# A change to a kernel

A Trainium2 kernel in Tile. Each change is traced through the code before it is run; then its result is given, and at the end why.

## The inputs

From the reference program:

~~~python
kernel_name = 'mk_seq_preln_d1_jaxref_r4_f59a8b'
~~~

The reference program's inputs, by name, type and shape:

~~~text
L0_attn_inputs: float32 [2, 1024, 1024]
L0_attn_conv_w: float32 [3, 1024, 768]
L0_attn_conv_b: float32 [768]
L0_attn_wq: float32 [256, 16, 64]
L0_attn_bq: float32 [16, 64]
L0_attn_wk: float32 [256, 16, 64]
L0_attn_bk: float32 [16, 64]
L0_attn_wv: float32 [256, 16, 64]
L0_attn_bv: float32 [16, 64]
L0_attn_wo: float32 [16, 64, 256]
L0_attn_bo: float32 [256]
L0_attn_proj_w: float32 [256, 1024]
L0_attn_proj_b: float32 [1024]
L0_ffn_W_base: float32 [1024, 1024]
L0_ffn_b_base: float32 [1024]
L0_ffn_lora_A: float32 [16, 8, 1024]
L0_ffn_lora_B: float32 [16, 1024, 8]
L0_ffn_router_W: float32 [16, 1024]
L0_ffn_router_b: float32 [16]
L0_ffn_domain_prior: float32 [16]
L0_ffn_active: int32 [4]
~~~

## The kernel

This version passes the check below.

~~~python
from contextlib import ExitStack
import concourse.bass as bass
import concourse.tile as tile
from concourse import mybir
from concourse.bass import ds, ts
from concourse.masks import make_identity
from concourse._compat import with_exitstack
F32 = mybir.dt.float32
FR = mybir.dt.float32r
BF = mybir.dt.bfloat16
I32 = mybir.dt.int32
U32 = mybir.dt.uint32
AF = mybir.ActivationFunctionType
ALU = mybir.AluOpType
AX = mybir.AxisListType
PSUM = bass.MemoryType.PSUM
DRAM = bass.MemoryType.DRAM
P = 128
NEG_INF = -1e9
LN_EPS = 1e-5
PRIOR_EPS = 1e-12
LORA_SCALING = 2.0
NV = 6
MV = (1 / 4, -1 / 6, -1 / 6, 1 / 24, 1 / 24, 1.0)
SLOT = {0: 0, 5: 1, 1: 2, 2: 3, 3: 4, 4: 5}
@with_exitstack
def preln_block_kernel(
    ctx: ExitStack,
    tc: tile.TileContext,
    x: bass.AP,
    conv_w: bass.AP,
    wq: bass.AP,
    wk: bass.AP,
    wv: bass.AP,
    wo: bass.AP,
    proj_w: bass.AP,
    proj_b: bass.AP,
    biases: bass.AP,
    w_base: bass.AP,
    b_base: bass.AP,
    lora_a: bass.AP,
    lora_b: bass.AP,
    active: bass.AP,
    causal: bass.AP,
    out: bass.AP,
):
    nc = tc.nc
    N, L, D = x.shape
    C = conv_w.shape[2]
    NDC = D // P
    NCC = C // P
    W, HD = wq.shape
    NWC = W // P
    NHP = HD // P
    DH = 64
    O = w_base.shape[1]
    EA = active.shape[1]
    R = 8
    E = lora_b.shape[0] // R
    RA = R + 1
    ZC = EA * RA
    J = L // 4
    JN = N * J
    TC = 512
    JC = TC // 4
    NB = TC // P
    NCHUNK = N * L // TC
    SCALE = 1.0 / 8.0
    xf = x.rearrange("n l d -> (n l) d")
    of = out.rearrange("n l d -> (n l) d")
    const = ctx.enter_context(tc.tile_pool(name="const", bufs=1))
    small = ctx.enter_context(tc.tile_pool(name="small", bufs=4))
    dram = ctx.enter_context(tc.tile_pool(name="dram", bufs=1, space=DRAM))
    identr = const.tile([P, P], FR, name="identr")
    ident = identr.bitcast(F32)
    mhalf = const.tile([P, 1], F32, name="mhalf")
    nc.gpsimd.memset(mhalf, -0.5)
    peps = const.tile([P, 1], F32, name="peps")
    nc.gpsimd.memset(peps, PRIOR_EPS)
    mask = const.tile([P, P], F32, name="mask")
    bia = const.tile([P, 32], F32, name="bia")
    bq8 = const.tile([P, NHP], F32, name="bq8")
    asel = const.tile([P, EA, NDC * RA + 2], F32, name="asel")
    lbias = const.tile([P, EA], F32, name="lbias")
    mdr = [dram.tile([NCHUNK, P, NV, JC], F32, name=f"mdr{c}") for c in range(NCC)]
    ohd = [dram.tile([NWC, P, 2, TC], F32, name=f"ohd{ch}") for ch in range(NCHUNK)]
    bg = ctx.enter_context(tc.tile_pool(name="bg", bufs=1))
    t2p = ctx.enter_context(tc.tile_pool(name="t2p", bufs=6))
    t4p = ctx.enter_context(tc.tile_pool(name="t4p", bufs=12))
    A4 = NHP + 3
    BIG = max(NDC * N * (2 * J + 1), 2 * NWC * 2 * HD, 4 * 2 * (ZC + O))
    def big(name, shape, dt):
        n = 1
        for k in shape:
            n *= k
        return bg.tile([P, BIG], dt, tag="big", name=name)[:, :n]
    def t2(name):
        return t2p.tile([P, TC], F32, tag="t2", name=name)
    eye = t2("eye")[:, :P]
    make_identity(nc, eye)
    nc.vector.tensor_copy(identr, eye)
    def t4(name, shape, dt=FR):
        return t4p.tile([P, *shape], dt, tag="t4", name=name)
    def split(hi, lo, src, on_pool=False):
        nc.scalar.copy(hi, src)
        eng = nc.gpsimd if on_pool else nc.vector
        return eng.tensor_tensor(lo, src, hi, ALU.subtract)
    def rstd_of(var, n):
        ve = small.tile([P, 1], F32, tag="lnve", name=f"lnve_{n}")
        nc.gpsimd.tensor_scalar(ve, var, LN_EPS, None, ALU.add)
        rs = small.tile([P, 1], F32, tag="lnrs", name=f"lnrs_{n}")
        nc.gpsimd.tensor_tensor(rs, ve, mhalf, ALU.pow)
        return rs
    def stats(src, n):
        st = small.tile([P, 2, 6], F32, tag="lnst", name=f"lnst_{n}")
        for h in range(2):
            nc.vector.bn_stats(st[:, h, :], src[:, ts(h, D // 2)])
        mv = small.tile([P, 2], F32, tag="lnmv", name=f"lnmv_{n}")
        nc.vector.bn_aggr(mv, st.rearrange("p a b -> p (a b)"))
        return mv
    def layernorm(dst, src, n):
        mv = stats(src, n)
        rs = rstd_of(mv[:, 1:2], n)
        nc.vector.tensor_scalar(dst, src, mv[:, 0:1], rs, ALU.subtract, ALU.mult)
    def three(ps, l, r, first, last):
        for i, (a, b) in enumerate(((0, 0), (0, 1), (1, 0))):
            nc.tensor.matmul(ps, l[a], r[b], start=first and i == 0, stop=last and i == 2)
    def wrap_index(dst, src, shape, tag):
        ng = small.tile(shape, I32, tag=tag, name=tag)
        nc.vector.tensor_scalar(ng, src, 0, E, ALU.is_lt, ALU.mult)
        nc.vector.tensor_tensor(dst, src, ng, ALU.add)
        nc.vector.tensor_scalar(dst, dst, 0, E - 1, ALU.max, ALU.min)
    ER = EA * R
    ZK = 3 * ER + 2
    bb = const.tile([P, O], FR, name="bb")
    idx_b = const.tile([3 * ER, 1], I32, name="idx_b")
    row = const.tile([P, 1], I32, name="row")
    row_r = const.tile([P, 1], I32, name="row_r")
    def gather_experts():
        act_a = const.tile([P, EA], I32, name="act_a")
        nc.sync.dma_start(act_a, active.to_broadcast([P, EA]))
        act_b = const.tile([3 * ER, 1], I32, name="act_b")
        for i in range(3):
            nc.sync.dma_start(
                act_b[ts(i, ER), :],
                active.rearrange("o e -> e o")[:, :, None].to_broadcast([EA, R, 1]),
            )
        nc.gpsimd.iota(row, pattern=[[0, 1]], base=0, channel_multiplier=1)
        nc.vector.tensor_scalar(row_r, row, R - 1, None, ALU.bitwise_and)
        idx_a = const.tile([P, EA], I32, name="idx_a")
        wrap_index(idx_a, act_a, [P, EA], "nga")
        nc.vector.tensor_scalar(idx_a, idx_a, P, None, ALU.mult)
        nc.vector.tensor_tensor(idx_a, idx_a, row.to_broadcast([P, EA]), ALU.add)
        wrap_index(idx_b, act_b, [3 * ER, 1], "ngb")
        nc.vector.tensor_scalar(idx_b, idx_b, R, None, ALU.mult)
        nc.vector.tensor_tensor(idx_b, idx_b, row_r[: 3 * ER, :], ALU.add)
        for e in range(EA):
            nc.gpsimd.indirect_dma_start(
                out=asel[:, e, :],
                out_offset=None,
                in_=lora_a,
                in_offset=bass.IndirectOffsetOnAxis(ap=idx_a[:, e : e + 1].bitcast(U32), axis=0),
            )
        nc.scalar.activation(lbias, asel[:, :, NDC * RA + 1], AF.Ln, bias=peps)
        nc.vector.tensor_tensor(lbias, lbias, asel[:, :, NDC * RA], ALU.add)
    def load_bb():
        is_lo = const.tile([ZK, 1], F32, name="is_lo")
        nc.vector.memset(is_lo[: 2 * ER], 0.0)
        nc.vector.memset(is_lo[ts(2, ER)], 1.0)
        nc.vector.tensor_scalar(row_r[ds(3 * ER, 2)], row[ds(3 * ER, 2)], 1, None, ALU.bitwise_and)
        nc.vector.tensor_copy(is_lo[ds(3 * ER, 2)], row_r[ds(3 * ER, 2)])
        sign = const.tile([ZK, 1], F32, name="sign")
        nc.vector.tensor_scalar(sign, is_lo, -2.0, 1.0, ALU.mult, ALU.add)
        raw = t4("braw", (O,), F32)[:ZK]
        nc.gpsimd.indirect_dma_start(
            out=raw[: 3 * ER],
            out_offset=None,
            in_=lora_b,
            in_offset=bass.IndirectOffsetOnAxis(ap=idx_b[:, :].bitcast(U32), axis=0),
        )
        nc.sync.dma_start(raw[3 * ER :], b_base.to_broadcast([2, O]))
        hi = t4("bhi", (O,))[:ZK]
        nc.scalar.copy(hi, raw)
        nc.scalar.mul(hi, hi, sign)
        nc.vector.scalar_tensor_tensor(bb[:ZK], raw, is_lo, hi, ALU.mult, ALU.add)
    right = ctx.enter_context(ExitStack())
    xep = right.enter_context(tc.tile_pool(name="xep", bufs=1, side="right"))
    xo = big("xo", (N, NDC, 2 * J + 1), F32).rearrange("p (n c j) -> p c n j", c=NDC, n=N)
    xe = xep.tile([P, N, NDC, 2 * J + 1], F32, name="xe").rearrange("p n c j -> p c n j")
    for n in range(N):
        nc.gpsimd.memset(xo[:, :, n, 0:1].rearrange("p c x -> p (c x)"), 0.0)
        nc.gpsimd.memset(xe[:, :, n, J : J + 1].rearrange("p c x -> p (c x)"), 0.0)
    home = {3: (xo, 1), 1: (xo, J + 1), 0: (xe, 0), 2: (xe, J + 1)}
    ph1 = ctx.enter_context(ExitStack())
    t3p = ph1.enter_context(tc.tile_pool(name="t3p", bufs=23))
    ps_m = ph1.enter_context(tc.tile_pool(name="ps_m", bufs=6, space=PSUM))
    ps_t = ph1.enter_context(tc.tile_pool(name="ps_t", bufs=2, space=PSUM))
    def t3(name, dt=F32):
        return t3p.tile([P, C], dt, tag="t3", name=name)
    xg = x.rearrange("n (b p r) d -> n b r p d", p=P, r=4)
    xts = {}
    def load_x(r, n, b):
        xt = t4(f"xt_{n}_{b}_{r}", (D,), F32)
        nc.sync.dma_start(xt, xg[n, b, r])
        xts[r, n, b] = xt
    tiles = [
        (r, n, b) for rs in ((3, 1), (0, 2)) for n in range(N) for b in range(L // TC) for r in rs
    ]
    moments = {}
    def ln_stats(i):
        k = "%d_%d_%d" % tiles[i]
        mv = stats(xts[tiles[i]], k)
        rs = rstd_of(mv[:, 1:2], k)
        moments[i] = mv, rs
    def ln_scale(i):
        k = "%d_%d_%d" % tiles[i]
        xt = xts[tiles[i]]
        mv, rs = moments.pop(i)
        if 4 <= i < 8 or (i >= 8 and i % 2 == 0):
            nb = small.tile([P, 1], F32, tag="lnnb", name=f"lnnb_{k}")
            nc.gpsimd.tensor_scalar(nb, mv[:, 0:1], rs, -1.0, ALU.mult, ALU.mult)
            nc.scalar.activation(xt, xt, AF.Identity, bias=nb, scale=rs)
        else:
            nc.vector.tensor_scalar(xt, xt, mv[:, 0:1], rs, ALU.subtract, ALU.mult)
    def ln_transpose(i):
        r, n, b = tiles[i]
        k = f"{n}_{b}_{r}"
        xt = xts.pop(tiles[i])
        dst, off = home[r]
        for h in range(2):
            pt = ps_t.tile([P, 4, P], F32, tag="tr", name=f"tr_{k}_{h}")
            for c in range(4):
                nc.tensor.transpose(pt[:, c, :], xt[:, ts(4 * h + c, P)], ident)
            nc.scalar.copy(dst[:, ts(h, 4), n, ds(off + b * P, P)], pt)
    raws, us, ukeep, vkeep = {}, {}, {}, {}
    def load_g(v, dc):
        raws[v, dc] = []
        for k in {0: (0,), 5: (2,)}.get(v, (0, 1, 2)):
            g = t3(f"g_{v}_{dc}_{k}")
            nc.sync.dma_start(g, conv_w[k, ts(dc, P), :])
            raws[v, dc].append(g)
    def weights(v, dc):
        if v in (0, 5):
            (u,) = raws.pop((v, dc))
        elif v in (1, 3):
            g0, g1, g2 = raws.pop((v, dc))
            if v == 1:
                nc.gpsimd.tensor_tensor(g0, g0, g2, ALU.add)
                nc.vector.tensor_tensor(g2, g0, g1, ALU.subtract)
                nc.vector.tensor_tensor(g0, g0, g1, ALU.add)
            else:
                nc.scalar.mul(g2, g2, 4.0)
                nc.gpsimd.tensor_tensor(g0, g0, g2, ALU.add)
                nc.vector.scalar_tensor_tensor(g2, g1, -2.0, g0, ALU.mult, ALU.add)
                nc.vector.scalar_tensor_tensor(g0, g1, 2.0, g0, ALU.mult, ALU.add)
            u, ukeep[v + 1, dc] = g0, g2
        else:
            u = ukeep.pop((v, dc))
        hl = [t3(f"u{i}_{v}_{dc}", FR) for i in range(2)]
        split(hl[0], hl[1], u, v in (0, 2, 4, 5) and dc % 2 == 1)
        us[v, dc] = hl
    def parts(dc, n):
        o, e = xo[:, dc, n, :], xe[:, dc, n, :]
        return (
            o[:, :, 0:J], e[:, :, 0:J], o[:, :, ds(J + 1, J)],
            e[:, :, ds(J + 1, J)], o[:, :, 1 : J + 1], e[:, :, 1 : J + 1],
        )
    pairs = [(v, n, dc) for v in (0, 5) for n in range(N) for dc in range(0, NDC, 2)]
    begun, vts = {}, {}
    def begin(q):
        v, n, dc = pairs[q]
        i = 0 if v == 0 else 1
        d = parts(ds(dc, 2), n)
        a = t2(f"va_{q}").rearrange("p (c j) -> p c j", c=2)
        nc.vector.scalar_tensor_tensor(a, d[i + 2], -5.0, d[i + 4], ALU.mult, ALU.add)
        nc.vector.scalar_tensor_tensor(a, d[i], 4.0, a, ALU.mult, ALU.add)
        begun[q] = a
    def finish(q):
        vt = t4(f"v_{q}", (2, 2, J))
        ins = split(vt[:, 0], vt[:, 1], begun.pop(q))
        vts[q] = [[vt[:, i, c, :] for i in range(2)] for c in range(2)]
        return ins
    def values_of(v, dc):
        k = f"{v}_{dc}"
        def tmp(name):
            return t2(f"{name}_{k}").rearrange("p (n j) -> p n j", n=N)
        d = parts(dc, slice(None))
        if v in (1, 3):
            if dc % 2 == 0:
                vkeep[v + 1, dc // 2] = t4(f"vkeep_{v}_{dc}", (2, N, J), F32)
            kp = vkeep[v + 1, dc // 2][:, dc % 2]
            a, b = tmp("va"), tmp("vb")
            if v == 1:
                nc.vector.scalar_tensor_tensor(a, d[2], -4.0, d[4], ALU.mult, ALU.add)
                nc.vector.scalar_tensor_tensor(b, d[1], -4.0, d[3], ALU.mult, ALU.add)
                nc.gpsimd.tensor_tensor(kp, a, b, ALU.subtract)
                nc.vector.tensor_tensor(a, a, b, ALU.add)
            else:
                nc.gpsimd.tensor_tensor(a, d[4], d[2], ALU.subtract)
                nc.vector.tensor_tensor(b, d[3], d[1], ALU.subtract)
                nc.vector.scalar_tensor_tensor(kp, b, -2.0, a, ALU.mult, ALU.add)
                nc.vector.scalar_tensor_tensor(a, b, 2.0, a, ALU.mult, ALU.add)
        else:
            a = vkeep[v, dc // 2][:, dc % 2]
        vt = t4(f"v_{k}", (2, N, J))
        split(vt[:, 0], vt[:, 1], a)
        return [vt[:, i].rearrange("p n j -> p (n j)") for i in range(2)]
    def evacuate(v, c, pm):
        st = t2(f"m_{v}_{c}")
        if v == 1:
            nc.scalar.activation(st, pm, AF.Identity, bias=bia[:, 24 + c : 25 + c], scale=MV[v])
        else:
            nc.scalar.activation(st, pm, AF.Copy, scale=MV[v])
        nc.scalar.dma_start(
            mdr[c][:, :, SLOT[v], :].rearrange("h p j -> p h j"),
            st.rearrange("p (h j) -> p h j", h=NCHUNK),
        )
        return st
    def mm(pm, v, dc, c, vt, first, last):
        three(pm, [u[:, ts(c, P)] for u in us[v, dc]], vt, first, last)
    AHEAD = 4
    order = [(v, dc) for v in (1, 2, 3, 4) for dc in range(NDC)]
    made = {}
    def make(i):
        if i < len(order):
            v, dc = order[i]
            weights(v, dc)
            made[v, dc] = values_of(v, dc)
    def load_ahead(i):
        if i < len(order) and order[i][0] in (1, 3):
            load_g(*order[i])
    for t in tiles[:4]:
        load_x(*t)
    nc.gpsimd.dma_start(bia, biases)
    nc.scalar.mul(bq8, bia[:, 0:NHP], SCALE)
    for dc in range(4):
        load_g(0, dc)
        if dc % 2:
            load_x(*tiles[4 + dc // 2])
    for t in tiles[6:8]:
        load_x(*t)
    for dc in range(4, NDC):
        load_g(0, dc)
    for t in tiles[8:12]:
        load_x(*t)
    with tc.manual_schedule(engines={mybir.EngineType.DVE}):
        ln_stats(0)
        for i in range(4):
            if i < 3:
                ln_stats(i + 1)
            else:
                weights(0, 0)
            ln_scale(i)
            ln_transpose(i)
        ln_stats(4)
        begin(0)
        begin(1)
        first = finish(0)
    with tc.issue_after(first.ins):
        for q in range(-2, len(pairs)):
            if q + 2 < len(pairs):
                v, n, dc = pairs[q + 2]
                if n == 0:
                    for d in (dc, dc + 1):
                        if (v, d) not in us:
                            weights(v, d)
                if q + 2 > 1:
                    begin(q + 2)
                if q + 2 > 0:
                    finish(q + 2)
            t = q + 6
            if t < len(tiles):
                if t > 4:
                    ln_stats(t)
                ln_scale(t)
                ln_transpose(t)
            if q < 0:
                continue
            v, n, dc = pairs[q]
            if (n, dc) == (0, 0):
                pms = [ps_m.tile([P, JN], F32, tag="m", name=f"pm_{v}_{c}") for c in range(NCC)]
            for i in range(2):
                for c in range(NCC):
                    mm(
                        pms[c][:, ts(n, J)], v, dc + i, c, vts[q][i],
                        dc + i == 0, dc + i == NDC - 1,
                    )
            if q < 4:
                load_g(5, dc)
                load_g(5, dc + 1)
            elif q < 8:
                load_x(*tiles[12 + dc // 2])
            elif q < 12:
                load_ahead(dc // 2)
            else:
                make(dc // 2)
            if (n, dc) == (1, NDC - 2):
                for c in range(NCC):
                    evacuate(v, c, pms[c])
    for i in range(AHEAD + 1):
        load_ahead(AHEAD + i)
    for i, (v, dc) in enumerate(order[: 3 * NDC]):
        make(i + AHEAD)
        load_ahead(i + 2 * AHEAD + 1)
        if dc == 0:
            pms = [ps_m.tile([P, JN], F32, tag="m", name=f"pm_{v}_{c}") for c in range(NCC)]
        vt = made.pop((v, dc))
        for c in range(NCC):
            mm(pms[c], v, dc, c, vt, dc == 0, dc == NDC - 1)
        if dc == NDC - 1:
            for c in range(NCC):
                evacuate(v, c, pms[c])
    right.close()
    wrp = right.enter_context(tc.tile_pool(name="wrp", bufs=1, side="right", reuse_waits="tile"))
    wqk = big("wqk", (2, 2, NWC, HD), FR).rearrange("p (q h c f) -> p q h c f", q=2, h=2, c=NWC)
    WR = max(2 * NWC * HD, 2 * 2 * (ZC + O))
    def wr(tag, name):
        return wrp.tile([P, WR], FR, tag=tag, name=name)
    wvt = wr("wr0", "wvt")[:, : 2 * NWC * HD].rearrange("p (h c f) -> p h c f", h=2, c=NWC)
    wot = wr("wr1", "wot")[:, : 2 * NHP * W].rearrange("p (h c f) -> p h c f", h=2, c=NHP)
    def load_split(dst, src, n):
        k, f = dst.shape[2:]
        per = max(1, 512 // f)
        for i in range(0, k, per):
            for a in range(0, f, 512):
                w = min(f, 512)
                raw = t3(f"raw_{n}_{i}_{a}")[:, : per * w].rearrange("p (c f) -> p c f", c=per)
                nc.sync.dma_start(
                    raw, src.rearrange("(c p) f -> p c f", p=P)[:, ds(i, per), ds(a, w)]
                )
                split(dst[:, 0, ds(i, per), ds(a, w)], dst[:, 1, ds(i, per), ds(a, w)], raw)
    load_split(wqk[:, 0], wq, "wq")
    load_split(wqk[:, 1], wk, "wk")
    nc.sync.dma_start(mask, causal)
    gather_experts()
    pms = [ps_m.tile([P, JN], F32, tag="m", name=f"pm_4_{c}") for c in range(NCC)]
    for dc in range(NDC // 2):
        make(3 * NDC + dc + AHEAD)
        for c in range(NCC):
            mm(pms[c], 4, dc, c, made[4, dc], dc == 0, False)
    ys, ms = {}, {}
    def tokens(ch, c, pool_tile, last=None):
        k = f"{ch}_{c}"
        if (ch, c) not in ms:
            m = pool_tile(f"ml_{k}").rearrange("p (v j) -> p v j", v=NV)
            nv = NV - 1 if ch == 0 else NV
            nc.sync.dma_start(m[:, :nv], mdr[c][ch, :, :nv])
            ms[ch, c] = m
            if ch == 0:
                return
        m = ms.pop((ch, c))
        pq = t2(f"pq_{k}").rearrange("p (a b j) -> p a b j", a=2, b=2)
        if last is None:
            m1, m2 = m[:, 2:6:2, :], m[:, 3:6:2, :]
            nc.vector.tensor_tensor(pq[:, 0], m1, m2, ALU.add)
            nc.vector.tensor_tensor(pq[:, 1], m1, m2, ALU.subtract)
        else:
            nc.vector.tensor_tensor(pq[:, 0, 0], m[:, 2], m[:, 3], ALU.add)
            nc.vector.tensor_tensor(pq[:, 1, 0], m[:, 2], m[:, 3], ALU.subtract)
            nc.vector.tensor_tensor(pq[:, 0, 1], m[:, 4], last, ALU.add)
            nc.vector.tensor_tensor(pq[:, 1, 1], m[:, 4], last, ALU.subtract)
        y = t2(f"y_{k}").rearrange("p (b r j) -> p b r j", b=NB, r=4)
        def blk(ap):
            return ap.rearrange("p (b j) -> p b j", b=NB)
        p1, p2, q1, q2 = (blk(pq[:, i, j]) for i in range(2) for j in range(2))
        nc.vector.tensor_tensor(y[:, :, 0, :], p1, p2, ALU.add)
        nc.vector.scalar_tensor_tensor(y[:, :, 1, :], q2, 2.0, q1, ALU.mult, ALU.add)
        nc.vector.scalar_tensor_tensor(y[:, :, 2, :], p2, 4.0, p1, ALU.mult, ALU.add)
        nc.vector.scalar_tensor_tensor(y[:, :, 3, :], q2, 8.0, q1, ALU.mult, ALU.add)
        y03 = y[:, :, 0:4:3, :].rearrange("p b r j -> p r b j")
        nc.vector.tensor_tensor(
            y03, y03, m[:, 0:2, :].rearrange("p r (b j) -> p r b j", b=NB), ALU.add
        )
        yt = t4(f"yt_{k}", (2, TC))
        yf = y.rearrange("p b r j -> p (b r j)")
        split(yt[:, 0], yt[:, 1], yf)
        ys[ch, c] = yt
    for c in range(NCC):
        tokens(0, c, t3)
    load_split(wvt, wv, "wv")
    load_split(wot, wo, "wo")
    load_bb()
    for c in range(NCC):
        for dc in range(NDC // 2, NDC):
            mm(pms[c], 4, dc, c, made[4, dc], False, dc == NDC - 1)
        st = evacuate(4, c, pms[c])
        tokens(0, c, t3, st[:, :JC])
    ph1.close()
    ap_ = ctx.enter_context(tc.tile_pool(name="att", bufs=2, reuse_waits="tile"))
    ps_b = ctx.enter_context(tc.tile_pool(name="ps_b", bufs=4, space=PSUM, reuse_waits="tile"))
    ps_s = ctx.enter_context(tc.tile_pool(name="ps_s", bufs=4, space=PSUM, reuse_waits="tile"))
    def ml(name):
        return ap_.tile([P, NV * JC], F32, tag="ml", name=name)
    def a4(name, shape, dt=F32):
        return ap_.tile([P, *shape], dt, tag="a4", name=name, bufs=A4)
    vhs, ps, oTs = {}, {}, {}
    def values(ch, g):
        vh = ap_.tile([P, NB, 512], F32, tag="vh", name=f"vh_{ch}_{g}")
        for b in range(NB):
            pv = ps_b.tile([P, 512], F32, tag="mm", name=f"pv_{ch}_{g}_{b}")
            for wc in range(NWC):
                yt = ys[ch, 2 * NWC + wc]
                three(
                    pv,
                    [yt[:, i, ts(b, P)] for i in range(2)],
                    [wvt[:, i, wc, ts(g, 512)] for i in range(2)],
                    wc == 0, wc == NWC - 1,
                )
            if b % 2 == 0:
                nc.vector.tensor_copy(vh[:, b, :], pv)
            else:
                nc.scalar.copy(vh[:, b, :], pv)
        vhs[g] = vh
    def queries_keys(ch, hp):
        res = []
        for q, (b_ap, sc) in enumerate(((bq8, SCALE), (bia[:, NHP : 2 * NHP], 1.0))):
            pq = ps_b.tile([P, TC], F32, tag="mm", name=f"pq_{ch}_{hp}_{q}")
            for wc in range(NWC):
                yt = ys[ch, q * NWC + wc]
                three(
                    pq,
                    [wqk[:, q, i, wc, ts(hp, P)] for i in range(2)],
                    [yt[:, i] for i in range(2)],
                    wc == 0, wc == NWC - 1,
                )
            qh = t2(f"qk_{ch}_{hp}_{q}")
            nc.scalar.activation(qh, pq, AF.Identity, bias=b_ap[:, hp : hp + 1], scale=sc)
            res.append(qh)
        return res
    def scores(ch, hp, qh, kh):
        s = [ps_s.tile([P, NB, P], F32, tag="tr", name=f"s_{ch}_{hp}_{j}") for j in range(2)]
        for j in range(2):
            for b in range(NB):
                nc.tensor.matmul(
                    s[j][:, b, :],
                    qh[ts(j, DH), ts(b, P)],
                    kh[ts(j, DH), ts(b, P)],
                    start=True,
                    stop=True,
                )
        p = a4(f"p_{ch}_{hp}", (2 * NB, P))
        for j in range(2):
            nc.vector.tensor_tensor(
                p[:, ts(j, NB), :], s[j], mask[:, None, :].to_broadcast([P, NB, P]), ALU.add
            )
        nmx = small.tile([P, 2 * NB], F32, tag="nmx", name=f"nmx_{ch}_{hp}")
        nc.vector.tensor_reduce(nmx, p, AX.X, ALU.max, negate=True)
        sm = small.tile([P, 2 * NB], F32, tag="sm", name=f"sm_{ch}_{hp}")
        for i in range(2 * NB):
            nc.scalar.activation(
                p[:, i, :],
                p[:, i, :],
                AF.Exp,
                bias=nmx[:, i : i + 1],
                accum_out=sm[:, i : i + 1],
            )
        rs = small.tile([P, 2 * NB], F32, tag="rs", name=f"rs_{ch}_{hp}")
        nc.vector.reciprocal(rs, sm)
        nc.gpsimd.tensor_tensor(
            p, p, rs[:, :, None].to_broadcast([P, 2 * NB, P]), ALU.mult
        )
        ps[ch, hp] = p
    def transpose_p(ch, hp):
        p = ps.pop((ch, hp))
        pT = a4(f"pT_{ch}_{hp}", (2, TC))
        for j in range(2):
            pt = ps_s.tile([P, TC], F32, tag="tr", name=f"pt_{ch}_{hp}_{j}")
            for b in range(NB):
                nc.tensor.transpose(pt[:, ts(b, P)], p[:, j * NB + b, :], ident)
            if j == 0:
                nc.vector.tensor_copy(pT[:, j, :], pt)
            else:
                nc.scalar.copy(pT[:, j, :], pt)
        return pT
    def attend(ch, hp, vh, pT):
        po = ps_b.tile([P, TC], F32, tag="mm", name=f"po_{ch}_{hp}")
        for b in range(NB):
            for j in range(2):
                nc.tensor.matmul(
                    po[ts(j, DH), ts(b, P)],
                    vh[:, b, ds((hp % 4) * P + j * DH, DH)],
                    pT[:, j, ts(b, P)],
                    start=True,
                    stop=True,
                )
        oT = a4(f"oT_{ch}_{hp}", (2, TC), FR)
        bv = bia[:, 2 * NHP + hp : 2 * NHP + hp + 1]
        nc.scalar.activation(oT[:, 0], po, AF.Identity, bias=bv)
        nc.vector.scalar_tensor_tensor(oT[:, 1], po, bv, oT[:, 0], ALU.add, ALU.subtract)
        oTs[hp] = oT
    pws, oht = {}, {}
    def out_proj(ch, h0, h1):
        for wc in range(NWC):
            if h0 == 0:
                pws[wc] = ps_b.tile([P, TC], F32, tag="mm", name=f"pw_{ch}_{wc}")
            for hp in range(h0, h1):
                three(
                    pws[wc],
                    [wot[:, i, hp, ts(wc, P)] for i in range(2)],
                    [oTs[hp][:, i] for i in range(2)],
                    hp == 0, hp == NHP - 1,
                )
            if h1 < NHP:
                continue
            pw = pws.pop(wc)
            oh = t4(f"oh_{ch}_{wc}", (2, TC))
            bo = bia[:, 30 + wc : 31 + wc]
            nc.scalar.activation(oh[:, 0], pw, AF.Identity, bias=bo)
            nc.vector.scalar_tensor_tensor(oh[:, 1], pw, bo, oh[:, 0], ALU.add, ALU.subtract)
            if ch < NCHUNK - 2:
                nc.sync.dma_start(ohd[ch][wc], oh.bitcast(F32))
            else:
                oht[ch, wc] = oh
    pwt = {}
    def load_pw():
        for wc in range(NWC):
            if wc == 1:
                pwt["b"] = t4("projb", (D,), F32)
                nc.sync.dma_start(pwt["b"], proj_b.to_broadcast([P, D]))
            pwt[wc] = [t4(f"pw{i}_{wc}", (D,)) for i in range(2)]
            for h in range(D // TC):
                raw = t2(f"raw_pw_{wc}_{h}")
                nc.sync.dma_start(raw, proj_w[ts(wc, P), ts(h, TC)])
                split(*(t[:, ts(h, TC)] for t in pwt[wc]), raw)
    wb = []
    def split_wb(t, k):
        t = t.rearrange("p (h c f) -> p h c f", h=2, c=k)
        for c in range(k):
            dc = len(wb)
            for h in range(O // TC):
                raw = t2(f"raw_wb_{dc}_{h}")
                nc.sync.dma_start(raw, w_base[ts(dc, P), ts(h, TC)])
                w = ds(ZC + h * TC, TC)
                split(t[:, 0, c, w], t[:, 1, c, w], raw, dc % 2 == 1)
            za = asel[:, :, ds(dc * RA, RA)]
            split(
                t[:, 0, c, :ZC].rearrange("p (e r) -> p e r", e=EA),
                t[:, 1, c, :ZC].rearrange("p (e r) -> p e r", e=EA),
                za,
            )
            wb.append([t[:, h, c, :] for h in range(2)])
    xr_of = xf.rearrange("(g j r) d -> g r j d", j=32, r=4)
    or_of = of.rearrange("(g j r) d -> g r j d", j=32, r=4)
    res, xTs = {}, {}
    def load_oh(ch):
        for wc in range(NWC):
            oht[ch, wc] = t4(f"oht_{ch}_{wc}", (2, TC))
            nc.sync.dma_start(oht[ch, wc].bitcast(F32), ohd[ch][wc])
    def load_xr(g):
        res[g] = a4(f"xr_{g}", (D,))
        nc.sync.dma_start(res[g], xr_of[g])
    def residual(g):
        ch, b = g // NB, g % NB
        xr = res[g]
        nc.gpsimd.tensor_tensor(xr, xr, pwt["b"], ALU.add)
        for h in range(D // 512):
            pp = ps_s.tile([P, 512], F32, tag="tr", name=f"pp_{g}_{h}")
            for wc in range(NWC):
                three(
                    pp,
                    [oht[ch, wc][:, i, ts(b, P)] for i in range(2)],
                    [pwt[wc][i][:, ts(h, 512)] for i in range(2)],
                    wc == 0, wc == NWC - 1,
                )
            nc.vector.tensor_tensor(xr[:, ts(h, 512)], pp, xr[:, ts(h, 512)], ALU.add)
        xn = a4(f"xn_{g}", (D,))
        layernorm(xn, xr, f"b{g}")
        res[g] = (xr, xn)
    def transpose_x(g):
        xn = res[g][1]
        xT = [a4(f"xT{i}_{g}", (NDC, P), FR) for i in range(2)]
        for h in range(2):
            pt = ps_s.tile([P, 4, P], F32, tag="tr", name=f"trx_{g}_{h}")
            for c in range(4):
                nc.tensor.transpose(pt[:, c, :], xn[:, ts(4 * h + c, P)], ident)
            split(xT[0][:, ts(h, 4), :], xT[1][:, ts(h, 4), :], pt)
        xTs[g] = xT
    cuts = [(0, 354), (354, 708), (708, ZC + O)]
    last_cuts = [(0, 402), (402, 804), (804, ZC + O)]
    def gate(g, pz):
        lg = small.tile([P, EA], F32, tag="lg", name=f"lg_{g}")
        nc.vector.tensor_tensor(lg, pz[:, :, R], lbias, ALU.add)
        nm = small.tile([P, 1], F32, tag="nm", name=f"nm_{g}")
        nc.vector.tensor_reduce(nm, lg, AX.X, ALU.max, negate=True)
        al = small.tile([P, EA], F32, tag="al", name=f"al_{g}")
        asum = small.tile([P, 1], F32, tag="asum", name=f"asum_{g}")
        nc.scalar.activation(al, lg, AF.Exp, bias=nm, accum_out=asum)
        ar = small.tile([P, 1], F32, tag="ar", name=f"ar_{g}")
        nc.vector.reciprocal(ar, asum)
        a2 = small.tile([P, EA], F32, tag="a2", name=f"a2_{g}")
        nc.vector.tensor_scalar(a2, al, ar, LORA_SCALING, ALU.mult, ALU.mult)
        zs = small.tile([P, ER], F32, tag="zs", name=f"zs_{g}")
        nc.vector.tensor_tensor(
            zs.rearrange("p (e r) -> p e r", r=R),
            pz[:, :, 0:R],
            a2[:, :, None].to_broadcast([P, EA, R]),
            ALU.mult,
        )
        zr = small.tile([P, ZK], FR, tag="zr", name=f"zr_{g}")
        nc.vector.memset(zr[:, 3 * ER :].bitcast(F32), 1.0)
        nc.vector.tensor_copy(zr[:, ts(0, ER)], zs)
        nc.vector.tensor_tensor(zr[:, ts(1, ER)], zs, zr[:, ts(0, ER)], ALU.subtract)
        nc.vector.tensor_copy(zr[:, ts(2, ER)], zs)
        return zr
    def ffn(g, last):
        x2 = res.pop(g)[0]
        xT = xTs.pop(g)
        def add_lora(zT, py, a, b):
            nc.tensor.matmul(
                py, zT, bb[:ZK, a:b], start=False, stop=True, skip_group_check=a == 0
            )
            nc.vector.tensor_tensor(x2[:, a:b], py, x2[:, a:b], ALU.add)
            if last:
                nc.sync.dma_start(or_of[g][:, :, a:b], x2[:, a:b])
        def lora():
            pzt = ps_s.tile([ZK, P], FR, tag="tr", name=f"pzt_{g}")
            nc.tensor.transpose(pzt, zr, identr)
            zT = small.tile([ZK, P], FR, tag="zT", name=f"zT_{g}", bufs=2)
            nc.scalar.copy(zT, pzt)
            return zT
        pys = []
        for k, (a, b) in enumerate(last_cuts if last else cuts):
            py = ps_b.tile([P, b - a], F32, tag="mm", name=f"py_{g}_{k}")
            for dc in range(NDC):
                if last and k == 2 and dc == 0:
                    zT = lora()
                if last and k == 2 and dc == 3:
                    while pys:
                        add_lora(zT, *pys.pop(0))
                three(
                    py,
                    [xT[i][:, dc, :] for i in range(2)],
                    [wb[dc][i][:, a:b] for i in range(2)],
                    dc == 0, k == 0 and dc == NDC - 1,
                )
            if k == 0:
                zr = gate(g, py[:, :ZC].rearrange("p (e r) -> p e r", e=EA))
                py, a = py[:, ZC:], ZC
            pys.append((py, a - ZC, b - ZC))
        if not last:
            zT = lora()
        while pys:
            add_lora(zT, *pys.pop(0))
        if not last:
            nc.sync.dma_start(or_of[g], x2)
    gs = [ch * NB + b for ch in (2, 3, 0, 1) for b in range(NB)]
    SKEW = 2
    steps = [(ch, hp) for ch in range(NCHUNK) for hp in range(NHP)]
    last = len(steps)
    qks = {0: queries_keys(*steps[0])}
    for i in range(last + SKEW):
        if i + 1 < last:
            qks[i + 1] = queries_keys(*steps[i + 1])
        pT = None
        if i >= SKEW:
            pT = transpose_p(*steps[i - SKEW])
        if i < last:
            ch, hp = steps[i]
            scores(ch, hp, *qks.pop(i))
            if ch + 1 < NCHUNK and 1 <= hp <= NCC:
                tokens(ch + 1, hp - 1, ml)
        if i >= SKEW:
            pch, php = steps[i - SKEW]
            if php % 4 == 0:
                values(pch, php // 4)
            attend(pch, php, vhs[php // 4], pT)
            if pch < NCHUNK - 1:
                if php == NHP - 1:
                    out_proj(pch, 0, NHP)
            elif php >= 3:
                out_proj(pch, 0 if php == 3 else php, php + 1)
        if i == last - 6:
            load_pw()
        if i == last - 4:
            for g in gs[:3]:
                load_xr(g)
        if i == last:
            residual(gs[0])
        if i == last + 1:
            transpose_x(gs[0])
            residual(gs[1])
        if i == last - 2:
            split_wb(big("wb0", (2, 4, ZC + O), FR), 4)
        if i == last - 1:
            split_wb(wr("wr0", "wb1")[:, : 4 * (ZC + O)], 2)
    split_wb(wr("wr1", "wb2")[:, : 4 * (ZC + O)], 2)
    for i, g in enumerate(gs):
        if i % NB == 0 and i // NB < 2:
            load_oh(i // NB)
        if i + 1 < len(gs):
            transpose_x(gs[i + 1])
        if i + 2 < len(gs):
            if i + 3 < len(gs):
                load_xr(gs[i + 3])
            residual(gs[i + 2])
        if i + 1 < len(gs):
            ffn(g, False)
    with tc.manual_schedule(engines={mybir.EngineType.PE}):
        ffn(gs[-1], True)
def kernel(**inputs):
    import numpy as np
    import concourse.bacc as bacc
    from concourse.bass_utils import run_bass_kernel_spmd
    a = {k: np.asarray(v) for k, v in inputs.items()}
    at = {k[len("L0_attn_"):]: v for k, v in a.items() if k.startswith("L0_attn_")}
    ff = {k[len("L0_ffn_"):]: v for k, v in a.items() if k.startswith("L0_ffn_")}
    dm = at["conv_w"].shape[1]
    ndc = dm // P
    w, h, dh = at["wq"].shape
    e, r, _ = ff["lora_A"].shape
    o = ff["W_base"].shape[0]
    def column(v):
        return v.reshape(-1, P).T
    la = np.concatenate(
        [
            ff["lora_A"].reshape(e, r, ndc, P).transpose(0, 3, 2, 1),
            ff["router_W"].reshape(e, ndc, P).transpose(0, 2, 1)[..., None],
        ],
        axis=-1,
    ).reshape(e, P, ndc * (r + 1))
    per_expert = np.stack([ff["router_b"], ff["domain_prior"]], axis=-1)
    la = np.concatenate([la, np.broadcast_to(per_expert[:, None, :], (e, P, 2))], axis=-1)
    at_row = 4 * (np.arange(P) % 32) + np.arange(P) // 32
    causal = np.where(at_row[:, None] >= at_row[None, :], 0.0, NEG_INF).astype(np.float32)
    arrays = {
        "x": at["inputs"],
        "conv_w": at["conv_w"],
        "wq": at["wq"].reshape(w, h * dh),
        "wk": at["wk"].reshape(w, h * dh),
        "wv": at["wv"].reshape(w, h * dh),
        "wo": at["wo"].reshape(h * dh, w),
        "proj_w": at["proj_w"],
        "proj_b": at["proj_b"].reshape(1, -1),
        "biases": np.concatenate(
            [column(at[k]) for k in ("bq", "bk", "bv", "conv_b", "bo")], axis=1
        ),
        "w_base": ff["W_base"].T,
        "b_base": ff["b_base"].reshape(1, -1),
        "lora_a": la.reshape(e * P, -1),
        "lora_b": ff["lora_B"].transpose(0, 2, 1).reshape(e * r, o),
        "active": ff["active"].reshape(1, -1),
        "causal": causal,
    }
    arrays = {f"in_{k}": np.ascontiguousarray(v) for k, v in arrays.items()}
    nc = bacc.Bacc("TRN2", target_bir_lowering=False, num_devices=1)
    args = [
        nc.dram_tensor(k, v.shape, mybir.dt.from_np(v.dtype), kind="ExternalInput").ap()
        for k, v in arrays.items()
    ]
    shape = at["inputs"].shape[:2] + (o,)
    args.append(nc.dram_tensor("out_0", shape, F32, kind="ExternalOutput").ap())
    with tile.TileContext(nc, schedule_with_timeline_sim=True) as tc:
        preln_block_kernel(tc, *args)
    r = run_bass_kernel_spmd(nc, [arrays], core_ids=[0])
    return r.results[0]["out_0"]
~~~

## The check

Each version is built for the chip and then run in the instruction-level simulator with its race detector on. The run must end, and the outputs must be finite and agree with the reference within bounds. A version can fail by a data race, a semaphore race, a deadlock, NaN or inf, wrong values, a read of memory that it has not written, or a refusal by the build. The simulator fills memory that was never written with NaN and refuses most reads of bytes that still belong to an earlier tile. Tile gives a tile its slot at its first write; tiles of one tag take their slots in the order in which the code first writes them, while other ready work may be reordered; a deadlock over slots is found when the kernel is built. The race detector takes semaphore waits and drains, with what follows from them, as order. Queue order serves between TensorE's matmuls and transposes, except in the row-tile case below; on another engine it does not order a compute instruction's write after an earlier compute instruction's read, whatever the distance. It also counts as data races, when nothing orders them, two engines on one PSUM bank and 32-partition quadrant, reads included; two matmuls from different row tiles of one tiling mode into one bank and quadrant; and two Pool instructions in which different Q7 cores both read or both write the same 16 partitions, the cores being counted from each operand's start partition. A wait on an engine's compute instruction covers its earlier compute instructions. Most reads of SBUF or PSUM bytes last written under another tensor's name are refused, padding included.

## Change 1, to the kernel above

~~~diff
--- before.py
+++ after.py
@@ -105,6 +105,9 @@
         nc.scalar.copy(hi, src)
         eng = nc.gpsimd if on_pool else nc.vector
         return eng.tensor_tensor(lo, src, hi, ALU.subtract)
+    def split_dve(hi, lo, src):
+        nc.scalar.copy(hi, src)
+        return nc.vector.tensor_tensor(lo, src, hi, ALU.subtract)
     def rstd_of(var, n):
         ve = small.tile([P, 1], F32, tag="lnve", name=f"lnve_{n}")
         nc.gpsimd.tensor_scalar(ve, var, LN_EPS, None, ALU.add)
@@ -185,18 +188,19 @@
         nc.vector.scalar_tensor_tensor(bb[:ZK], raw, is_lo, hi, ALU.mult, ALU.add)
     right = ctx.enter_context(ExitStack())
     xep = right.enter_context(tc.tile_pool(name="xep", bufs=1, side="right"))
-    xo = big("xo", (N, NDC, 2 * J + 1), F32).rearrange("p (n c j) -> p c n j", c=NDC, n=N)
-    xe = xep.tile([P, N, NDC, 2 * J + 1], F32, name="xe").rearrange("p n c j -> p c n j")
+    xo = big("xo", (NDC, N, 2 * J + 1), F32).rearrange("p (c n j) -> p c n j", c=NDC, n=N)
+    xe = xep.tile([P, NDC, N, 2 * J + 1], F32, name="xe")
     for n in range(N):
         nc.gpsimd.memset(xo[:, :, n, 0:1].rearrange("p c x -> p (c x)"), 0.0)
         nc.gpsimd.memset(xe[:, :, n, J : J + 1].rearrange("p c x -> p (c x)"), 0.0)
     home = {3: (xo, 1), 1: (xo, J + 1), 0: (xe, 0), 2: (xe, J + 1)}
     ph1 = ctx.enter_context(ExitStack())
     t3p = ph1.enter_context(tc.tile_pool(name="t3p", bufs=23))
-    ps_m = ph1.enter_context(tc.tile_pool(name="ps_m", bufs=6, space=PSUM))
-    ps_t = ph1.enter_context(tc.tile_pool(name="ps_t", bufs=2, space=PSUM))
+    ps_m = ph1.enter_context(tc.tile_pool(name="ps_m", bufs=8, space=PSUM))
     def t3(name, dt=F32):
         return t3p.tile([P, C], dt, tag="t3", name=name)
+    def bank(name):
+        return ps_m.tile([P, JN], F32, tag="m", name=name)
     xg = x.rearrange("n (b p r) d -> n b r p d", p=P, r=4)
     xts = {}
     def load_x(r, n, b):
@@ -209,26 +213,42 @@
     moments = {}
     def ln_stats(i):
         k = "%d_%d_%d" % tiles[i]
-        mv = stats(xts[tiles[i]], k)
-        rs = rstd_of(mv[:, 1:2], k)
-        moments[i] = mv, rs
+        xt = xts[tiles[i]]
+        if i % 2 == 0:
+            mv = stats(xt, k)
+            rs = rstd_of(mv[:, 1:2], k)
+            mean = mv[:, 0:1]
+        else:
+            junk = t4(f"junk_{k}", (D,), F32)
+            sx = small.tile([P, 1], F32, tag="lnsx", name=f"lnsx_{k}")
+            nc.scalar.activation(junk, xt, AF.Copy, accum_out=sx)
+            nm = small.tile([P, 1], F32, tag="lnnm", name=f"lnnm_{k}")
+            nc.gpsimd.tensor_scalar(nm, sx, -1.0 / D, None, ALU.mult)
+            sq = small.tile([P, 1], F32, tag="lnsq", name=f"lnsq_{k}")
+            nc.scalar.activation(junk, xt, AF.Square, bias=nm, accum_out=sq)
+            va = small.tile([P, 1], F32, tag="lnva", name=f"lnva_{k}")
+            nc.gpsimd.tensor_scalar(va, sq, 1.0 / D, None, ALU.mult)
+            rs = rstd_of(va, k)
+            mean = small.tile([P, 1], F32, tag="lnme", name=f"lnme_{k}")
+            nc.gpsimd.tensor_scalar(mean, nm, -1.0, None, ALU.mult)
+        moments[i] = mean, rs
     def ln_scale(i):
         k = "%d_%d_%d" % tiles[i]
         xt = xts[tiles[i]]
-        mv, rs = moments.pop(i)
-        if 4 <= i < 8 or (i >= 8 and i % 2 == 0):
+        mean, rs = moments.pop(i)
+        if i < 4 and i % 2 == 0:
+            nc.vector.tensor_scalar(xt, xt, mean, rs, ALU.subtract, ALU.mult)
+        else:
             nb = small.tile([P, 1], F32, tag="lnnb", name=f"lnnb_{k}")
-            nc.gpsimd.tensor_scalar(nb, mv[:, 0:1], rs, -1.0, ALU.mult, ALU.mult)
+            nc.gpsimd.tensor_scalar(nb, mean, rs, -1.0, ALU.mult, ALU.mult)
             nc.scalar.activation(xt, xt, AF.Identity, bias=nb, scale=rs)
-        else:
-            nc.vector.tensor_scalar(xt, xt, mv[:, 0:1], rs, ALU.subtract, ALU.mult)
     def ln_transpose(i):
         r, n, b = tiles[i]
         k = f"{n}_{b}_{r}"
         xt = xts.pop(tiles[i])
         dst, off = home[r]
         for h in range(2):
-            pt = ps_t.tile([P, 4, P], F32, tag="tr", name=f"tr_{k}_{h}")
+            pt = bank(f"tr_{k}_{h}").rearrange("p (c j) -> p c j", c=4)
             for c in range(4):
                 nc.tensor.transpose(pt[:, c, :], xt[:, ts(4 * h + c, P)], ident)
             nc.scalar.copy(dst[:, ts(h, 4), n, ds(off + b * P, P)], pt)
@@ -245,66 +265,71 @@
         elif v in (1, 3):
             g0, g1, g2 = raws.pop((v, dc))
             if v == 1:
-                nc.gpsimd.tensor_tensor(g0, g0, g2, ALU.add)
+                nc.vector.tensor_tensor(g0, g0, g2, ALU.add)
                 nc.vector.tensor_tensor(g2, g0, g1, ALU.subtract)
                 nc.vector.tensor_tensor(g0, g0, g1, ALU.add)
             else:
-                nc.scalar.mul(g2, g2, 4.0)
-                nc.gpsimd.tensor_tensor(g0, g0, g2, ALU.add)
+                nc.vector.scalar_tensor_tensor(g0, g2, 4.0, g0, ALU.mult, ALU.add)
                 nc.vector.scalar_tensor_tensor(g2, g1, -2.0, g0, ALU.mult, ALU.add)
                 nc.vector.scalar_tensor_tensor(g0, g1, 2.0, g0, ALU.mult, ALU.add)
             u, ukeep[v + 1, dc] = g0, g2
         else:
             u = ukeep.pop((v, dc))
         hl = [t3(f"u{i}_{v}_{dc}", FR) for i in range(2)]
-        split(hl[0], hl[1], u, v in (0, 2, 4, 5) and dc % 2 == 1)
+        split_dve(hl[0], hl[1], u)
         us[v, dc] = hl
     def parts(dc, n):
-        o, e = xo[:, dc, n, :], xe[:, dc, n, :]
+        o, e = (
+            t[:, dc, n, :] if isinstance(n, int) else t[:, dc].rearrange("p c n j -> p (c n) j")
+            for t in (xo, xe)
+        )
         return (
             o[:, :, 0:J], e[:, :, 0:J], o[:, :, ds(J + 1, J)],
             e[:, :, ds(J + 1, J)], o[:, :, 1 : J + 1], e[:, :, 1 : J + 1],
         )
-    pairs = [(v, n, dc) for v in (0, 5) for n in range(N) for dc in range(0, NDC, 2)]
+    def ends(d, i, a):
+        nc.vector.scalar_tensor_tensor(a, d[i + 2], -5.0, d[i + 4], ALU.mult, ALU.add)
+        nc.vector.scalar_tensor_tensor(a, d[i], 4.0, a, ALU.mult, ALU.add)
+    first_units = [(0, 0, 2), (0, 2, 2), (0, 4, 4), (1, 0, 4), (1, 4, 4)]
     begun, vts = {}, {}
     def begin(q):
-        v, n, dc = pairs[q]
-        i = 0 if v == 0 else 1
-        d = parts(ds(dc, 2), n)
-        a = t2(f"va_{q}").rearrange("p (c j) -> p c j", c=2)
-        nc.vector.scalar_tensor_tensor(a, d[i + 2], -5.0, d[i + 4], ALU.mult, ALU.add)
-        nc.vector.scalar_tensor_tensor(a, d[i], 4.0, a, ALU.mult, ALU.add)
+        n, dc, k = first_units[q]
+        a = t4(f"va_0_{q}", (4, J), F32)[:, :k]
+        ends(parts(ds(dc, k), n), 0, a)
         begun[q] = a
     def finish(q):
-        vt = t4(f"v_{q}", (2, 2, J))
-        ins = split(vt[:, 0], vt[:, 1], begun.pop(q))
-        vts[q] = [[vt[:, i, c, :] for i in range(2)] for c in range(2)]
+        n, dc, k = first_units[q]
+        hl = [t4(f"v{i}_0_{q}", (4, J))[:, :k] for i in range(2)]
+        ins = split_dve(hl[0], hl[1], begun.pop(q))
+        for c in range(k):
+            vts[n, dc + c] = [h[:, c] for h in hl]
         return ins
     def values_of(v, dc):
         k = f"{v}_{dc}"
         def tmp(name):
-            return t2(f"{name}_{k}").rearrange("p (n j) -> p n j", n=N)
-        d = parts(dc, slice(None))
-        if v in (1, 3):
-            if dc % 2 == 0:
-                vkeep[v + 1, dc // 2] = t4(f"vkeep_{v}_{dc}", (2, N, J), F32)
-            kp = vkeep[v + 1, dc // 2][:, dc % 2]
+            return t4(f"{name}_{k}", (2 * N, J), F32)
+        d = parts(ds(dc, 2), None)
+        if v == 5:
+            a = tmp("va")
+            ends(d, 1, a)
+        elif v in (1, 3):
+            kp = vkeep[v + 1, dc] = tmp("vkeep")
             a, b = tmp("va"), tmp("vb")
             if v == 1:
                 nc.vector.scalar_tensor_tensor(a, d[2], -4.0, d[4], ALU.mult, ALU.add)
                 nc.vector.scalar_tensor_tensor(b, d[1], -4.0, d[3], ALU.mult, ALU.add)
-                nc.gpsimd.tensor_tensor(kp, a, b, ALU.subtract)
+                nc.vector.tensor_tensor(kp, a, b, ALU.subtract)
                 nc.vector.tensor_tensor(a, a, b, ALU.add)
             else:
-                nc.gpsimd.tensor_tensor(a, d[4], d[2], ALU.subtract)
+                nc.vector.tensor_tensor(a, d[4], d[2], ALU.subtract)
                 nc.vector.tensor_tensor(b, d[3], d[1], ALU.subtract)
                 nc.vector.scalar_tensor_tensor(kp, b, -2.0, a, ALU.mult, ALU.add)
                 nc.vector.scalar_tensor_tensor(a, b, 2.0, a, ALU.mult, ALU.add)
         else:
-            a = vkeep[v, dc // 2][:, dc % 2]
-        vt = t4(f"v_{k}", (2, N, J))
-        split(vt[:, 0], vt[:, 1], a)
-        return [vt[:, i].rearrange("p n j -> p (n j)") for i in range(2)]
+            a = vkeep.pop((v, dc))
+        hl = [t4(f"v{i}_{k}", (2 * N, J)) for i in range(2)]
+        split_dve(hl[0], hl[1], a)
+        return [[h[:, ts(c, N)].rearrange("p n j -> p (n j)") for h in hl] for c in range(2)]
     def evacuate(v, c, pm):
         st = t2(f"m_{v}_{c}")
         if v == 1:
@@ -318,17 +343,19 @@
         return st
     def mm(pm, v, dc, c, vt, first, last):
         three(pm, [u[:, ts(c, P)] for u in us[v, dc]], vt, first, last)
-    AHEAD = 4
-    order = [(v, dc) for v in (1, 2, 3, 4) for dc in range(NDC)]
+    order = [(v, dc) for v in (5, 1, 2, 3, 4) for dc in range(0, NDC, 2)]
     made = {}
     def make(i):
         if i < len(order):
             v, dc = order[i]
             weights(v, dc)
-            made[v, dc] = values_of(v, dc)
+            weights(v, dc + 1)
+            made[v, dc], made[v, dc + 1] = values_of(v, dc)
     def load_ahead(i):
-        if i < len(order) and order[i][0] in (1, 3):
-            load_g(*order[i])
+        if i < len(order) and order[i][0] in (5, 1, 3):
+            v, dc = order[i]
+            load_g(v, dc)
+            load_g(v, dc + 1)
     for t in tiles[:4]:
         load_x(*t)
     nc.gpsimd.dma_start(bia, biases)
@@ -341,7 +368,7 @@
         load_x(*t)
     for dc in range(4, NDC):
         load_g(0, dc)
-    for t in tiles[8:12]:
+    for t in tiles[8:10]:
         load_x(*t)
     with tc.manual_schedule(engines={mybir.EngineType.DVE}):
         ln_stats(0)
@@ -352,62 +379,68 @@
                 weights(0, 0)
             ln_scale(i)
             ln_transpose(i)
-        ln_stats(4)
         begin(0)
         begin(1)
         first = finish(0)
+    AHEAD = 2
     with tc.issue_after(first.ins):
-        for q in range(-2, len(pairs)):
-            if q + 2 < len(pairs):
-                v, n, dc = pairs[q + 2]
-                if n == 0:
-                    for d in (dc, dc + 1):
-                        if (v, d) not in us:
-                            weights(v, d)
-                if q + 2 > 1:
-                    begin(q + 2)
-                if q + 2 > 0:
-                    finish(q + 2)
-            t = q + 6
-            if t < len(tiles):
-                if t > 4:
-                    ln_stats(t)
-                ln_scale(t)
-                ln_transpose(t)
-            if q < 0:
-                continue
-            v, n, dc = pairs[q]
-            if (n, dc) == (0, 0):
-                pms = [ps_m.tile([P, JN], F32, tag="m", name=f"pm_{v}_{c}") for c in range(NCC)]
-            for i in range(2):
+        weights(0, 1)
+        finish(1)
+        for dc in (2, 3):
+            weights(0, dc)
+        begin(2)
+        finish(2)
+        todo = list(range(4, len(tiles)))
+        def normalize(k):
+            for i in todo[:k]:
+                ln_stats(i)
+                ln_scale(i)
+                ln_transpose(i)
+            del todo[:k]
+        pms = [bank(f"pm_0_{c}") for c in range(NCC)]
+        for q, (n, dc, k) in enumerate(first_units):
+            if q == 0:
+                normalize(2)
+                for d in (4, 5):
+                    weights(0, d)
+            elif q == 1:
+                normalize(2)
+                for d in (6, 7):
+                    weights(0, d)
+                begin(3)
+                finish(3)
+            elif q == 2:
+                begin(4)
+                finish(4)
+                normalize(4)
+            elif q == 3:
+                normalize(4)
+            for i in range(dc, dc + k):
                 for c in range(NCC):
-                    mm(
-                        pms[c][:, ts(n, J)], v, dc + i, c, vts[q][i],
-                        dc + i == 0, dc + i == NDC - 1,
-                    )
-            if q < 4:
-                load_g(5, dc)
-                load_g(5, dc + 1)
-            elif q < 8:
-                load_x(*tiles[12 + dc // 2])
-            elif q < 12:
-                load_ahead(dc // 2)
+                    mm(pms[c][:, ts(n, J)], 0, i, c, vts[n, i], i == 0, i == NDC - 1)
+            if q == 0:
+                load_ahead(0)
+                for t in tiles[10:12]:
+                    load_x(*t)
+            elif q == 1:
+                for t in tiles[12:16]:
+                    load_x(*t)
             else:
-                make(dc // 2)
-            if (n, dc) == (1, NDC - 2):
-                for c in range(NCC):
-                    evacuate(v, c, pms[c])
-    for i in range(AHEAD + 1):
-        load_ahead(AHEAD + i)
-    for i, (v, dc) in enumerate(order[: 3 * NDC]):
+                load_ahead(q - 1)
+            if q >= 3:
+                make(q - 3)
+        for c in range(NCC):
+            evacuate(0, c, pms[c])
+    for i, (v, dc) in enumerate(order[: 4 * NDC // 2]):
+        load_ahead(i + AHEAD + 2)
         make(i + AHEAD)
-        load_ahead(i + 2 * AHEAD + 1)
         if dc == 0:
-            pms = [ps_m.tile([P, JN], F32, tag="m", name=f"pm_{v}_{c}") for c in range(NCC)]
-        vt = made.pop((v, dc))
-        for c in range(NCC):
-            mm(pms[c], v, dc, c, vt, dc == 0, dc == NDC - 1)
-        if dc == NDC - 1:
+            pms = [bank(f"pm_{v}_{c}") for c in range(NCC)]
+        for d in (dc, dc + 1):
+            vt = made.pop((v, d))
+            for c in range(NCC):
+                mm(pms[c], v, d, c, vt, d == 0, d == NDC - 1)
+        if dc == NDC - 2:
             for c in range(NCC):
                 evacuate(v, c, pms[c])
     right.close()
@@ -433,9 +466,10 @@
     load_split(wqk[:, 1], wk, "wk")
     nc.sync.dma_start(mask, causal)
     gather_experts()
-    pms = [ps_m.tile([P, JN], F32, tag="m", name=f"pm_4_{c}") for c in range(NCC)]
+    pms = [bank(f"pm_4_{c}") for c in range(NCC)]
     for dc in range(NDC // 2):
-        make(3 * NDC + dc + AHEAD)
+        if dc % 2 == 0:
+            make(len(order) - NDC // 2 + dc // 2 + AHEAD)
         for c in range(NCC):
             mm(pms[c], 4, dc, c, made[4, dc], dc == 0, False)
     ys, ms = {}, {}
~~~

### Trace

1. Hunks in order.
   - `split_dve` is added: ACT copy, DVE subtract.
   - `xo` and `xe` become (NDC, N, 2J+1). `ps_m` takes 8 banks and `ps_t` goes; `bank()` uses tag "m".
   - `ln_stats` for odd i moves to ACT with a t4 `junk` and five new small tags. `ln_scale` takes `mean`.
   - `weights` goes to DVE with `split_dve`. `parts` and `ends` are rewritten, `first_units` has 5 units, and `values_of` makes two dc per call in t4 tiles.
   - `order` has 20 pair entries with v=5 first. The first loop is rewritten, AHEAD=2, and the main loop has 16 trips.
   - The pm_4 tail calls `make` on even dc only.

2. Sizes. `bia` has 32 columns, with conv_b at 24 and bo at 30, so NHP=8, NCC=6, C=768, W=256 and NWC=2. D=1024 and NDC=8. N=2, L=1024, J=256, JN=512. `active` has 4 entries, so EA=4 and ER=32, and `ts(2, ER)` starts at 64; ZC=36, O=1024.

3. New layout. `xo` has 8·2·513 = 8208 elements, within BIG = 8·1060 = 8480. The strides are c: 1026, n: 513. `"p c n j -> p (c n) j"` merges, since 1026 = 2·513. The memset views keep c at stride 1026 with x of size 1. Zeros sit at xo index 0 and xe index J. Tile copies fill xo 1..512 and xe 0..255 and 257..512, so every element read by `parts` is written under its own name.

4. Operand shapes. `va_0_q[:, :k]` is [P,k,256], matching `parts(ds(dc, k), n)`. In `values_of`, tiles are (4,256), exactly 4 KiB. Row index is 2c+n, and `h[:, ts(c, N)]` takes rows 2c and 2c+1, which gives [n j] for that dc in the order of the bank. This closes.

5. Arithmetic. v=3: `g2*4+g0`, then -2g1 and +2g1 added, as before. For v=0 and v=5, `ends` has the old coefficients and i=0/1. Odd LN: nm = -sum/D, Square(x+nm) is summed and divided by D to give the variance, and mean = -nm. The Trainium skill's ScalarE page has func(scale·in+bias) and an accumulator output, so both activations compute this. `nb` = mean·rs·(-1). Pool touches only SBUF here. The second `junk` write follows the first under tracked dependencies.

6. Does the shared "m" tag starve? Order: tr of tiles 0..3 (8 banks), tiles 4 and 5 (4), pm_0 (6), then tr of 6..15. Each tr is freed by its ACT copy. With six pm_0 banks held, two rotate, as `ps_t` did. pm_5 takes the two free banks and the rest after `evacuate(0)`. Every bank view is [P,512] fp32, 2 KiB.

7. Accumulation in pm_0: units 0 to 2 run n=0 over dc 0..7, and units 3 and 4 run n=1. The n=1 start clears bits over the whole bank by the Trainium skill's PSUM page, but n=0's data is complete and stays. ACT reads only after both groups.

8. t4 slots (12), early part. Ten xt are loaded; junk_1 makes 11. After tiles 0..3 there remain xt4..9 (6). va0 and va1 make 8; finish(0) leaves 9; finish(1) leaves 10; begin(2) gives 11; v0_0_2 is 12 and v1_0_2 would be number 13. Does it hang? xt4 is even, so its stats are `bn_stats` without junk. Its scale, transpose and copy need no t4 slot, and they are not after the blocked DVE write by dependency: `issue_after` adds only an edge to `first`. Its copy may wait for begin(2)'s read of `xo`, which already has its slot. xt4 frees and v1 proceeds.

9. Next, xt5..9 (5) plus six v are 11, and junk_5 is 12. Unit 0's matmuls free two, and xt10 and xt11 load. q=1: after tiles 6 and 7, unit 3's v and unit 1's matmuls, 8 are live; xt12..15 make 12. q=2: va_0_4 is number 13. Unit 2's matmuls need only existing v, u and banks and free two; xt8, even, frees a third. The three tiles va, v0 and v1 fit, then va goes, 11 remain and junk_9 is 12. Tile 8 writes `xe` while begin(4) reads `xo`, so no cycle forms.

10. t4 later. Worst is `make(7)`: 3 kept, 4 v, then kp, a, b = 10; b goes, two v come: 11. Fits. The tail has v(4,4..7) in 4 tiles plus braw and bhi, later six yt: 10.

11. t3 slots (23). q=1: 16 u plus 2 g of v=5. i=0: 18 after load, 20 after make, 16 after matmuls. i=1: load gives 22, and `weights(5, 6)` needs number 24. Matmuls (5,2),(5,3) have all inputs and free 4. i=2: 20+6=26; matmuls (5,4),(5,5) free 4, giving 22, then (5,6),(5,7) free 4 more before u of v=1. i=3: 18+6=24; matmuls (1,0),(1,1) are ready, because `evacuate(5)` depends on nothing later. i=8..11 load v=3: kept 2 plus g 12 plus 6 = 20 at most once ready matmuls run. No cycle.

12. Index coverage. `load_ahead` gets 0,1,2,3, then i+4 from i=0; `make` gets 0,1, then 2..17, and the tail 18 and 19 at dc 0 and 2. `made[4, dc]` exists before each use. Tiles loaded: 0..9, 10..11, 12..15; normalised 4+2+2+4+4 = 16. Weights of v=0: 0, 1, 2-3, 4-5, 6-7. All precede their matmuls.

13. SBUF bytes per partition at the tightest point, t3 open beside `wrp`: const 6816, small 5376, big 33920, t2 12288, t4 49152, t3 70656, wrp 33920: 212128. Five new tags × 4 × 32 B add 640: 212768. About 208 KiB is usable, so less than 224 B remain. Tight, but it fits by the printed lines; the later att pool (67584) is smaller than t3.

14. Removed waits: the Pool parts of `weights` and `values_of` are now DVE, with dependencies tracked as before. `manual_schedule` loses `ln_stats(4)`, now under `normalize`, which issues after `first`. No order is lost.

15. Weighing. No wrong index, stale read or unordered access appears. The riskiest new access is the first write of va_0_4 with all 12 t4 slots held, closed by unit 2's ready matmuls and even tile 8, which needs no junk. The residual risk is the thin SBUF margin, then a slot cycle. The forecast is that the version passes.

Verdict before the run: it passes the check (chance of passing: 77 in 100).

### Result

The version passed the check.

## Why change 1 passed

A near version read memory that it had not written, or went out of bounds:

~~~text
RuntimeError: Attempt to read data for sbuf tensor xe_106 (id: 20) accessed memory that's partially uninitialized
~~~

From that version to this one:

~~~diff
--- before.py
+++ after.py
@@ -400,16 +400,20 @@
         pms = [bank(f"pm_0_{c}") for c in range(NCC)]
         for q, (n, dc, k) in enumerate(first_units):
-            if q < 2:
+            if q == 0:
                 normalize(2)
-                for d in (4 + 2 * q, 5 + 2 * q):
+                for d in (4, 5):
                     weights(0, d)
-                if q == 1:
-                    begin(3)
-                    finish(3)
+            elif q == 1:
+                normalize(2)
+                for d in (6, 7):
+                    weights(0, d)
+                begin(3)
+                finish(3)
             elif q == 2:
                 begin(4)
                 finish(4)
-            if q >= 1:
-                normalize(2)
+                normalize(4)
+            elif q == 3:
+                normalize(4)
             for i in range(dc, dc + k):
                 for c in range(NCC):
~~~

The easiest place to break is the order of the last LayerNorm tiles against the first v=5 transform. `order` now begins with v=5, and `if q >= 3: make(q - 3)` calls `make(0)` at q=3. Its `ends(d, 1, a)` uses d[1], d[3] and d[5], all views of `xe`, for both n.

`xe` is filled by tiles 8 to 15. Here `normalize(2)` at q=0 and q=1 handles 4 to 7, and `normalize(4)` at q=2 and q=3 handles 8 to 11 and 12 to 15. All 16 tiles are therefore traced before `make(0)`, and the tracked dependencies hold the read back.

The near version handled 4-5 at q=0, 6-9 at q=1, 10-11 at q=2, 12-13 at q=3 and 14-15 only at q=4. Its `make(0)` preceded the copies for r=0 and r=2 of n=1, b=1, so columns 128..255 and 385..512 of `xe` for n=1 were unwritten. That matches "partially uninitialized" on `xe_106`; the message does not name the reader, but the code leaves only one: `values_of` alone reads `xe`, and `make(1)` comes at q=4, after tiles 14 and 15. The v=0 units read only `xo`, so they were safe.

Neither the message nor the check states the rule behind this. Tile derives dependencies from each tile's access history in code order, so a read traced before its writer does not wait for it; the check then fails a read of memory that was not written.

On a chip. No chip run of this version is shown, and a pass in the simulator leaves that open.

The trace in hindsight. The deciding fact was only half reached. Step 3 says "every element read by `parts` is written under its own name", which gives coverage but not order. Step 12 counts "4+2+2+4+4 = 16" and lists `make` indices, but never sets tile 15 at q=3 against `make(0)` at q=3. Step 15 ranked `va_0_4` as the riskiest access, while the near run failed on `xe`. 

Recounted and holding: va_0_4 meets 8 xt plus 4 v, which is 12 slots; i=1 needs t3 number 24; the total of 212768 bytes leaves less than 224. The pass settles the doubts on space and slot cycles for this build. No step rested on left-out lines.

To carry over. When a software-pipelined loop is rescheduled, list for each trip which tiles are written before the first consumer call in code order; full coverage by the end of the loop is not enough.
